# A change to a kernel

A Trainium2 kernel in raw Bass. Each change is traced through the code before it is run; then its result is given, and at the end why.

## The inputs

From the reference program:

~~~python
kernel_name = 'mk_adaln_d2_jaxref_r8_4f40ed'
~~~

The reference program's inputs, by name, type and shape:

~~~text
L0_attn_x: float32 [16, 512, 128]
L0_attn_w_attn: float32 [128, 384]
L0_attn_w_proj: float32 [128, 128]
L0_ffn_W_r: float32 [128, 128]
L0_ffn_W_k: float32 [128, 128]
L0_ffn_W_v: float32 [128, 128]
L0_ffn_mu_r: float32 [128]
L0_ffn_mu_k: float32 [128]
L0_c: float32 [16, 128]
L0_wmod: float32 [128, 768]
L1_attn_Wq: float32 [128, 128]
L1_attn_Wk: float32 [128, 128]
L1_attn_Wv: float32 [128, 128]
L1_attn_Wg: float32 [128, 128]
L1_attn_Wo: float32 [128, 128]
L1_attn_gn_w: float32 [128]
L1_attn_gn_b: float32 [128]
L1_ffn_Wqkv: float32 [384, 128]
L1_ffn_bqkv: float32 [384]
L1_ffn_Wo: float32 [128, 128]
L1_ffn_bo: float32 [128]
L1_ffn_g1: float32 [128]
L1_ffn_be1: float32 [128]
L1_ffn_g2: float32 [128]
L1_ffn_be2: float32 [128]
L1_ffn_Wg: float32 [8, 128]
L1_ffn_W1: float32 [8, 128, 512]
L1_ffn_b1: float32 [8, 512]
L1_ffn_W2: float32 [8, 512, 128]
L1_ffn_b2: float32 [8, 128]
L1_c: float32 [16, 128]
L1_wmod: float32 [128, 768]
~~~

## The kernel

This version passes the check below. Parts that the changes do not touch are left out, as marked.

~~~python
from contextlib import ExitStack
import concourse.bass as bass
from concourse import mybir
F32 = mybir.dt.float32
I32 = mybir.dt.int32
U32 = mybir.dt.uint32
ALU = mybir.AluOpType
ACT = mybir.ActivationFunctionType
AX = mybir.AxisListType
B, T, C = 16, 512, 128
P = 128
TPB = T // P
NT = B * TPB
H, D = 16, 8
# ... lines 15 to 18 left out
E, DF = 8, 512
FC = DF // P
SLOTS = 71
CAP = B * T + P
TO, RS, MR, XO, GO = P, P + 1, P + 2, P + 3, 2 * P + 3
# ... lines 24 to 30 left out
def wait(e, sem, value):
    if isinstance(value, int) and value <= 0:
        return
    e.wait_ge(sem, value)
def prologue(nc, A, K):
    with ExitStack() as ctx:
        sb = lambda n, s, d=F32: ctx.enter_context(nc.sbuf_tensor(n, s, d))
        sem = lambda n: ctx.enter_context(nc.semaphore(n))
# ... lines 39 to 41 left out
        raw = sb("raw", [P, 12, P])
# ... lines 43 to 53 left out
        mod_ps, mod_done, gate_done = sem("mod_ps"), sem("mod_done"), sem("gate_done")
# ... lines 55 to 57 left out
        bo_ps, vrep, zset, stats = sem("bo_ps"), sem("vrep"), sem("zset"), sem("stats0")
# ... lines 59 to 70 left out
        with nc.Block() as block:
            @block.sync
            def _(sp):
# ... lines 74 to 85 left out
            def _(act):
# ... lines 87 to 114 left out
            def _(pe):
# ... lines 116 to 154 left out
            def _(pool):
# ... lines 156 to 162 left out
            def _(v):
                count = [0]
                def link(ins):
                    count[0] += 1
                    ins.then_inc(chain, 1)
                    v.wait_ge(chain, count[0])
# ... lines 169 to 174 left out
                def x_stats(n):
                    if n % 16 == 0:
                        v.wait_ge(K.x_in[n // 16], 16)
                    tile_stats(v, K, K.X, n, stats)
# ... lines 179 to 203 left out
def finish_stats_vector(v, K, var_ready, std_ready, rstd_ready, part=0, n=slice(0, NT)):
# ... lines 205 to 219 left out
def finish_stats_scalar(act, K, var_ready, std_ready, rstd_ready, part=0, n=slice(0, NT)):
# ... lines 221 to 223 left out
def tile_stats(v, K, x, n, done):
    v.bn_stats(K.bn[:, ds(n, 1), :].rearrange("p a f -> p (a f)"), x[:, ds(n, 1), :].rearrange("p a f -> p (a f)"))\
     .then_inc(done, 1)
def attention(nc, A, K, layer):
# ... lines 228 to 231 left out
    with ExitStack() as ctx:
        sb = lambda n, s, d=F32: ctx.enter_context(nc.sbuf_tensor(f"a{layer}_{n}", s, d))
        sem = lambda n: ctx.enter_context(nc.semaphore(f"a{layer}_{n}"))
# ... lines 235 to 263 left out
        var_ready, std_ready, rstd_ready = sem("var"), sem("std"), sem("rstd")
        half_done, tab_in = sem("half_done"), sem("tab_in")
        xn_ready, xn_T, hT_ready = sem("xn_ready"), sem("xn_T"), sem("hT_ready")
        qkv_ps, v_ready, e_ready, qk_ready = sem("qkv_ps"), sem("v_ready"), sem("e_ready"), sem("qk_ready")
        ones_set, relu_done = sem("ones_set"), sem("relu_done")
# ... lines 269 to 274 left out
        aff_done, sq_done, var_done, sd_done = sem("aff_done"), sem("sq_done"), sem("var_done"), sem("sd_done")
# ... lines 276 to 288 left out
        def act_normalise(act, b, t):
            wait(act, xn_T, 4 * b - 3 + t)
            act.activation(xn[:, t, :], tile(K.X, 4 * b + t), ACT.Identity, bias=column(K.nmr, 4 * b + t),
                           scale=column(K.rstd, 4 * b + t)).then_inc(xn_ready, 1)
# ... lines 293 to 298 left out
        def act_modulate(act, b):
# ... lines 300 to 303 left out
            act.activation(hT[:, :], pT[:, :], ACT.Identity, bias=column(K.mod[:, sh, :], b),
                           scale=column(K.mod[:, scl, :], b)).then_inc(hT_ready, 1)
# ... lines 306 to 416 left out
        def act_yT(act, b, t):
# ... lines 418 to 422 left out
            else:
                wait(act, yT_ready, m)
                act.activation(yaff[:, :], pI[:, YT:YT + P], ACT.Identity, bias=K.cols[:, GN_B:GN_B + 1],
                               scale=K.cols[:, GN_W:GN_W + 1]).then_inc(aff_done, 1)
# ... lines 427 to 453 left out
        def vec_sum(v, b, t):
# ... lines 455 to 457 left out
            rows = D
            if t > 0:
                v.wait_ge(inter_ready, 3 * b + t)
                rows = D + 1
# ... lines 462 to 530 left out
        def act_batch(act, b, half, last=False, more=True):
# ... lines 532 to 553 left out
        def vec_batch(v, b, last=False):
            for t in range(TPB):
                before, out, done = near(b, t, -1), near(b, t, -3), near(b, t, -4)
# ... lines 557 to 578 left out
        def pool_batch(pool, b, half, last=False):
# ... lines 580 to 588 left out
        with nc.Block() as block:
            @block.tensor
            def _(pe):
# ... lines 592 to 611 left out
            def _(act):
# ... lines 613 to 639 left out
            def _(v):
# ... lines 641 to 669 left out
            def _(pool):
# ... lines 671 to 684 left out
            def _(sp):
# ... lines 686 to 697 left out
                if layer == 1:
                    by_batch = A["xs"].rearrange("(t p b) f -> b p t f", p=P, t=TPB)
                    by_group = A["xs"].rearrange("(g n p) f -> g p n f", p=P, n=4)
                    with sp.Fori(0, B - 1) as b:
                        sp.wait_ge(x_done, 4 * b + 4)
                        sp.dma_start(by_batch[ds(b, 1), :, :, :].rearrange("o p t f -> (o p) t f"),
                                     K.X[:, ds(4 * b, 4), :]).then_inc(x_out, 16)
                    for t in range(TPB):
                        sp.wait_ge(x_done, 4 * (B - 1) + t + 1)
                        sp.dma_start(by_batch[B - 1, :, t, :], K.X[:, 4 * (B - 1) + t, :]).then_inc(x_out, 16)
                        if t == 0:
                            sp.wait_ge(x_out, 16 * B)
                            for g in range(4):
                                sp.dma_start(K.X[:, 4 * g:4 * g + 4, :], by_group[g]).then_inc(x_back, 16)
# ... lines 712 to 714 left out
def token_shift_ffn(nc, A, K):
    with ExitStack() as ctx:
        sb = lambda n, s, d=F32: ctx.enter_context(nc.sbuf_tensor(f"f_{n}", s, d))
        sem = lambda n: ctx.enter_context(nc.semaphore(f"f_{n}"))
# ... lines 719 to 723 left out
        var_ready, std_ready, rstd_ready = sem("var"), sem("std"), sem("rstd")
# ... lines 725 to 738 left out
        def act_normalise(act, b):
            for t in range(TPB):
                wait(act, xn_T, 4 * b - 3 + t)
                act.activation(xn[:, t, :], K.X[:, ds(4 * b + t, 1), :].rearrange("p a f -> p (a f)"), ACT.Identity,
                               bias=K.nmr[:, ds(4 * b + t, 1)], scale=K.rstd[:, ds(4 * b + t, 1)]).then_inc(xn_ready, 1)
        def act_h(act, b, p):
            act.wait_ge(xn_T, 4 * b + 4)
            wait(act, xr_ready, b - 1)
            act.activation(h[:, p, 1:T + 1], pT[p][:, :], ACT.Identity, bias=K.mod[:, SB0, ds(b, 1)],
                           scale=K.mod[:, CB0, ds(b, 1)]).then_inc(h_ready, 1)
# ... lines 749 to 758 left out
        def vec_mix(v, b, p):
            v.wait_ge(d_ready, b + 1)
            wait(v, k_ps, b - 1)
            v.scalar_tensor_tensor(out=xk[:, p, :], in0=d[:, p, :], scalar=K.cols[:, MU_K:MU_K + 1],
                                   in1=h[:, p, 0:T], op0=ALU.mult, op1=ALU.add).then_inc(xk_ready, 1)
            wait(v, r_ps, b - 1)
            v.scalar_tensor_tensor(out=xr[:, p, :], in0=d[:, p, :], scalar=K.cols[:, MU_R:MU_R + 1],
                                   in1=h[:, p, 0:T], op0=ALU.mult, op1=ALU.add).then_inc(xr_ready, 1)
# ... lines 767 to 795 left out
        def vec_gate(v, b, p):
# ... lines 797 to 799 left out
            v.tensor_tensor(vm[:, p, :], pV[p][:, :], sg[:, p, :], ALU.mult).then_inc(vm_ready, 1)
        def vec_stats(v, b):
            for t in range(TPB):
                tile_stats(v, K, K.X, 4 * b + t, bn_done)
        def vec_residual(v, b, p):
            v.wait_ge(vm_ready, b + 1)
            x = K.X[:, ds(4 * b, 4), :].rearrange("p a f -> p (a f)")
            v.tensor_tensor(x, vm[:, p, :], x, ALU.add).then_inc(x_done, 1)
        def pe_rows(pe):
            pe.wait_ge(prep_set, 2)
            for e in range(E):
                at = 32 * (e % 4)
                pe.matmul(pV[e // 4][at:at + 32, :], be1[:, 0:32], K.w1[:, e, 0:DF], start=True, stop=True,
# ... lines 813 to 819 left out
        def pe_columns(pe):
# ... lines 821 to 829 left out
            for i, w in enumerate((W_FQ, W_FK, W_FV)):
                mm = pe.matmul(bias_ps[i], K.W[:, w, :], bo_col[:, :], start=True, stop=True)
            mm.then_inc(prep_ps, 1)
        def vec_columns(v):
# ... lines 834 to 838 left out
            v.tensor_copy(K.c8[:, :], c8_ps).then_inc(prep_done, 1)
            for i, to in enumerate((BQ, BK)):
                v.tensor_tensor(K.cols[:, to:to + 1], K.cols[:, to:to + 1], bias_ps[i][:, 0:1], ALU.subtract).then_inc(prep_done, 1)
            v.tensor_scalar(K.cols[:, BVO:BVO + 1], bias_ps[2][:, 0:1], -1.0, None, ALU.mult).then_inc(prep_done, 1)
# ... lines 843 to 866 left out
        def act_step(act, s, p):
# ... lines 868 to 887 left out
        def run(e, step, between=None):
            step(e, 0, 0)
            if between:
                between(e)
            step(e, 1, 1)
            with e.Fori(1, B // 2 - 2) as i:
                step(e, 2 * i, 0)
                step(e, 2 * i + 1, 1)
            for s in range(B - 4, B + 1):
                step(e, s, s % 2)
        with nc.Block() as block:
            @block.tensor
            def _(pe):
# ... lines 901 to 904 left out
                run(pe, pe_step, between=pe_router)
            @block.scalar
            def _(act):
                finish_stats_scalar(act, K, var_ready, std_ready, rstd_ready)
# ... lines 909 to 913 left out
                run(act, act_step)
            @block.vector
            def _(v):
                v.memset(h[:, :, 0:1], 0.0).then_inc(col_zero, 1)
                finish_stats_vector(v, K, var_ready, std_ready, rstd_ready)
# ... lines 919 to 921 left out
                run(v, vec_step, between=vec_router)
# ... lines 923 to 925 left out
            def _(pool):
                pool.tensor_copy(be1[:, :], K.cols[:, BE1:BE1 + 1].to_broadcast([P, P])).then_inc(prep_set, 1)
                pool.tensor_scalar(wg1[:, :], K.wg8[:, :], K.cols[:, G1:G1 + 1], None, ALU.mult).then_inc(prep_set, 1)
                b2 = K.w1[:, :, DF + FC:]
                pool.wait_ge(rstd_ready, 2)
                pool.tensor_tensor(b2, b2, K.rows[:, 1, :].unsqueeze(1).to_broadcast([P, E, P]), ALU.add).then_inc(b2_done, 1)
                pool.tensor_tensor(K.tab[:, 0, :], K.tab[:, 0, :], K.bo[:, :], ALU.add).then_inc(b2_done, 1)
                pool.wait_ge(col_zero, 1)
                pool_diff(pool, 0, 0)
                run(pool, pool_step)
            @block.sync
            def _(sp):
# ... lines 938 to 940 left out
def attend_and_route(nc, A, K, slot_row, expert):
    G = NT // 4
    UG, RG, VG = 7, 6, 5
    with ExitStack() as ctx:
        sb = lambda n, s, d=F32: ctx.enter_context(nc.sbuf_tensor(f"m_{n}", s, d))
        sem = lambda n: ctx.enter_context(nc.semaphore(f"m_{n}"))
        pb = lambda n: ctx.enter_context(nc.psum_tensor(f"m_{n}", [P, 512], F32))
        pT, pq, pk, pS, pO = (pb(n) for n in ("pT", "pq", "pk", "pS", "pO"))
        rows_ps = ctx.enter_context(nc.psum_tensor("m_rows_ps", [P, 3 * 512], F32))
        four = lambda at: rows_ps[:, at:at + 4 * PE_].rearrange("p (t f) -> p t f", f=PE_)
# ... lines 951 to 957 stand in the diff
        kc, kx = sb("kc", [P, 2, 4 * P]), K.kx
        v_ = sb("v", [P, VG, 4, PE_])
        sm, ex, pn = (sb(n, [P, 16, 32]) for n in ("sm", "ex", "pn"))
        mx, sm_sum = sb("mx", [P, 16]), sb("sum", [P, 16])
        mask = sb("mask", [2, P + 32], mybir.dt.bfloat16)
        pc, ax = sb("pc", [P, 2, 16, 32]), K.ax
        oT = sb("oT", [P, 4 * P])
        x_in = [sem(f"x_in{g}") for g in range(G)]
        stats, var_ready, std_ready, rstd_ready = sem("stats"), sem("var"), sem("std"), sem("rstd")
# ... lines 967 to 972 left out
        o_ps, oT_ready, w_ps, u_ready, bn_done = sem("o_ps"), sem("oT_ready"), sem("w_ps"), sem("u_ready"), sem("bn_done")
        gate_done, xb_ready, mask_ready, lg_ready = sem("gate_done"), sem("xb_ready"), sem("mask_ready"), sem("lg_ready")
        before, ones, steps = (sb(n, [P, P]) for n in ("before", "ones", "steps"))
        tie, caps, ids = sb("tie", [P, E]), sb("caps", [P, E]), sb("ids", [P, NT])
        c8, ubn = K.c8, sb("ubn", [P, 4, 6])
        uln, umv, pick, raw = sb("uln", [P, 8]), sb("umv", [P, 16, 2]), sb("pick", [P, 8, E]), sb("raw", [P, 16, E])
        gb = sb("gb", [P, P])
        best, posf = sb("best", [P, 8]), sb("posf", [P, 8])
        hot, upto, reset = (sb(n, [P, E, 9]) for n in ("hot", "upto", "reset"))
        dest = sb("dest", [P, 2, 8], U32)
        filled, count_, fill, ends, spare = (K.X[:, 7, E * i:E * i + E] for i in range(5))
        fill_i, fill_t, pad_at = (sb(n, [P, E], I32) for n in ("fill_i", "fill_t", "pad_at"))
        beyond = K.X[:, 0:5, :].rearrange("p a f -> p (a f)")[:, 0:SLOTS * E].rearrange("p (j e) -> p j e", e=E)
        pad = K.X[:, 8:12, :].rearrange("p a f -> p (a f)")[:, 0:ROW]
        expf, jump = K.X[:, 5, 0:SLOTS], K.X[:, 6, 0:SLOTS]
        scaled = sem("scaled")
        tab_in = sem("tab_in")
        ln_ready, uln_ready = sem("ln"), sem("uln")
        chain, hot_ready, pos_ps, pos_read, dest_ready = (sem("chain"), sem("hot_ready"), sem("pos_ps"), sem("pos_read"),
                                                          sem("dest_ready"))
        var_done, place_done, rstd_done, mr_done, sum_ps = (sem("var_done"), sem("place_done"), sem("rstd_done"),
                                                            sem("mr_done"), sem("sum_ps"))
        ones_set, gate_in, pads_out, pads_ready = sem("ones_set"), sem("gate_in"), sem("pads_out"), sem("pads_ready")
# ... lines 996 to 1014 stand in the diff
            v.wait_ge(var_ready, 5 * part + 2)
            v.scalar_tensor_tensor(out=K.std[:, n], in0=K.diff[:, n], scalar=P / 4.0, in1=K.diff[:, n],
                                   op0=ALU.mult, op1=ALU.mult).then_inc(var_ready, 1)
# ... lines 1018 to 1029 stand in the diff
        def pool_scale(pool, g):
            pool.wait_ge(xn_ready, 4 * g + 4)
            wait(pool, h_T, g - UG + 1)
            wait(pool, u_ready, g - UG + 1)
            pool.tensor_tensor(U[:, held(g), :], xn[:, :, :], over(K.tab[:, 1, :]), ALU.mult).then_inc(h1_ready, 1)
        def pool_h(pool, g):
            pool.wait_ge(h1_ready, g + 1)
            pool.tensor_tensor(U[:, held(g), :], U[:, held(g), :], over(K.tab[:, 0, :]), ALU.add).then_inc(h_ready, 1)
        def pool_xb(pool, g):
            pool.wait_ge(xn_ready, 4 * g + 4)
            pool.wait_ge(gate_done, 1)
            x = K.X[:, ds(4 * g, 4), :]
            pool.tensor_tensor(x, x, over(gb[:, :]), ALU.add).then_inc(xb_ready, 1)
# ... lines 1043 to 1058 left out
        def pe_v(pe, g):
            wait(pe, u_ready, g - 3)
            wait(pe, lg_ready, g - 3)
            wait(pe, pos_read, (g - 5) // 2)
# ... lines 1063 to 1066 left out
        def act_q(act, g):
            act.wait_ge(q_ps, g + 1)
            wait(act, s_ps, g - 1)
            act.activation(qT[:, g % 2, :], pq[:, :], ACT.Identity, bias=K.cols[:, BQ:BQ + 1]).then_inc(q_ready, 1)
        def act_k(act, g):
# ... lines 1072 to 1074 left out
            act.activation(kc[:, g % 2, :], pk[:, :], ACT.Identity, bias=K.cols[:, BK:BK + 1]).then_inc(kc_ready, 1)
        def sp_kx(sp, g):
            sp.wait_ge(kc_ready, g + 1)
            wait(sp, s_ps, g - 1)
            for hd in range(FH):
                rows = slice(32 * hd, 32 * hd + 32)
                sp.dma_start(kx[rows, g % 2, hd, :], kc[rows, g % 2, :]).then_inc(kx_in[g % 2], 16)
        def act_v(act, g):
            act.wait_ge(v_ps, g + 1)
            wait(act, o_ps, g - VG + 1)
            wait(act, lg_ready, g - VG + 1)
            act.activation(v_[:, g % VG, :, :], pv, ACT.Copy).then_inc(v_ready, 1)
        def pe_scores(pe, g):
# ... lines 1088 to 1091 left out
            pe.matmul(pS[:, :], mask[:, 0:P], mask[:, P:].unsqueeze(1).to_broadcast([2, 16, 32]), start=True, stop=False,
# ... lines 1093 to 1095 left out
            for t in range(4):
                for c in range(4):
                    at = t * P + 32 * c
                    mm = pe.matmul(pS[32 * c:32 * c + 32, t * P:(t + 1) * P].rearrange("p (h s) -> p h s", h=FH),
                                   qT[:, g % 2, at:at + 32], kx[:, g % 2, :, at:at + 32], start=False, stop=True,
                                   skip_group_check=True)
            mm.then_inc(s_ps, 1)
        def vec_max(v, g):
            v.wait_ge(s_ps, g + 1)
            v.tensor_reduce(mx[:, :], pS[:, :].rearrange("p (a s) -> p a s", s=32), AX.X, ALU.max).then_inc(mx_ready, 1)
        def vec_shift(v, g):
            v.wait_ge(mx_ready, g + 1)
            wait(v, ex_ready, g)
            v.tensor_tensor(sm[:, :, :], pS[:, :].rearrange("p (a s) -> p a s", s=32),
                            mx[:, :].unsqueeze(2).to_broadcast([P, 16, 32]), ALU.subtract).then_inc(sm_ready, 1)
        def act_exp(act, g):
            act.wait_ge(sm_ready, g + 1)
            wait(act, pn_ready, g)
            act.activation(flat(ex), flat(sm), ACT.Exp, scale=float(FD) ** -0.5).then_inc(ex_ready, 1)
        def vec_total(v, g):
            v.wait_ge(ex_ready, g + 1)
            wait(v, rc_ready, g)
            v.tensor_reduce(sm_sum[:, :], ex[:, :, :], AX.X, ALU.add).then_inc(sum_ready, 1)
# ... lines 1119 to 1124 left out
        def vec_probs(v, g):
            v.wait_ge(rc_ready, g + 1)
            wait(v, pc_ready, g)
            v.tensor_tensor(pn[:, :, :], ex[:, :, :], rc.unsqueeze(2).to_broadcast([P, 16, 32]),
                            ALU.mult).then_inc(pn_ready, 1)
# ... lines 1130 to 1134 left out
        def sp_ax(sp, g):
            sp.wait_ge(pc_ready, g + 1)
            wait(sp, o_ps, g - 1)
            for c in range(4):
                rows = slice(32 * c, 32 * c + 32)
                sp.dma_start(ax[rows, g % 2, c, :], pc[rows, g % 2, :, :].rearrange("p a s -> p (a s)"))\
                  .then_inc(ax_in[g % 2], 16)
        def pe_values(pe, g):
# ... lines 1143 to 1145 left out
            for t in range(4):
                for hd in range(FH):
                    at = t * P + 32 * hd
                    mm = pe.matmul(pO[32 * hd:32 * hd + 32, t * P:(t + 1) * P].rearrange("p (c s) -> p c s", c=4),
                                   v_[:, g % VG, t, 32 * hd:32 * hd + 32], ax[:, g % 2, :, at:at + 32],
                                   start=True, stop=True, skip_group_check=True)
            mm.then_inc(o_ps, 1)
        def act_o(act, g):
            act.wait_ge(o_ps, g + 1)
            wait(act, w_ps, g)
            act.activation(oT[:, :], pO[:, :], ACT.Identity, bias=K.cols[:, BVO:BVO + 1]).then_inc(oT_ready, 1)
        def pe_out(pe, g):
            pe.wait_ge(oT_ready, g + 1)
            pe.wait_ge(v_ready, min(g + 4, G))
            wait(pe, u_ready, g)
            wait(pe, lg_ready, g)
            for t in range(4):
                mm = pe.matmul(pU[:, t, :], oT[:, t * P:(t + 1) * P], K.wo[:, :], start=True, stop=True)
            mm.then_inc(w_ps, 1)
        def vec_u(v, g):
            v.wait_ge(w_ps, g + 1)
            v.wait_ge(h_ready, g + 1)
            if g >= RG:
                v.wait_ge(rows_out[g % RG], 64 * (g // RG))
            v.tensor_tensor(S[:, ring(g), 0:P], pU[:, :, 0:P], U[:, held(g), :], ALU.add).then_inc(u_ready, 1)
        def vec_logits(v, g):
            v.wait_ge(w_ps, g + 1)
            v.wait_ge(v_ready, g + 1)
            wait(v, hot_ready, g // 2 - 1)
            v.tensor_tensor(raw[:, 4 * (g % 4):4 * (g % 4) + 4, :], pU[:, :, P:], v_[:, g % VG, :, P:], ALU.add)\
             .then_inc(lg_ready, 1)
        def vec_stats(v, g):
            v.wait_ge(u_ready, g + 1)
            wait(v, var_done, 4 * g)
            for t in range(4):
                v.bn_stats(ubn[:, t, :], S[:, 4 * (g % RG) + t, 0:P]).then_inc(bn_done, 1)
            v.tensor_copy(S[:, ring(g), TO], ids[:, 4 * g:4 * g + 4]).then_inc(place_done, 1)
        def vec_var(v, g):
            v.wait_ge(bn_done, 4 * g + 4)
            wait(v, uln_ready, g // 2 - 1)
            wait(v, mr_done, g // 2 - 1)
# ... lines 1187 to 1245 stand in the diff
                .then_inc(rows_out[g % RG], 16)
        def act_scale_w1(act, e):
            act.activation(K.w1[:, e, 0:DF], K.w1[:, e, 0:DF], ACT.Identity, scale=K.cols[:, G1:G1 + 1]).then_inc(scaled, 1)
        def there(g):
            return 0 <= g < G
        def pe_step(pe, s):
            if there(s):
                pe_scores(pe, s)
            if there(s + 2):
                pe_qk(pe, s + 2)
                pe_v(pe, s + 2)
            if there(s - 1):
                pe_values(pe, s - 1)
            if there(s + 3):
# ... lines 1260 to 1267 stand in the diff
            if there(s + 2):
                act_q(act, s + 2)
                act_k(act, s + 2)
            if there(s):
# ... lines 1272 to 1309 stand in the diff
                    pool_row(pool, s - 5, 0)
                pool.wait_ge(s_ps, min(s + 1, G))
                if there(s + 3):
                    pool_xb(pool, s + 3)
                if there(s - 5):
# ... lines 1315 to 1321 stand in the diff
                pool_row(pool, s - 5, 0)
            if there(s + 4):
                pool_scale(pool, s + 4)
            if there(s - 5):
                pool_row(pool, s - 5, 1)
            if there(s + 4):
                pool_h(pool, s + 4)
            if there(s - 5):
                pool_row(pool, s - 5, 2)
# ... lines 1331 to 1334 left out
        def even(g):
            return there(g) and g % 2 == 0
        def run(e, step, before={}):
            for s in range(-4, G + 5):
                if s in before:
                    before[s]()
                step(e, s)
        with nc.Block() as block:
            @block.sync
            def _(sp):
                xs = A["xs"].rearrange("(g n p) f -> g p n f", p=P, n=4)
                for g in range(4, G):
                    sp.dma_start(K.X[:, 4 * g:4 * g + 4, :], xs[g]).then_inc(x_in[g], 16)
                sp.dma_start(before[:, :], A["k_before"]).then_inc(tab_in, 16)
                sp.dma_start(caps[:, :], A["k_caps"]).then_inc(tab_in, 16)
                sp.dma_start(steps[:, :], A["k_steps"]).then_inc(tab_in, 16)
                sp.dma_start(tie[:, :], A["k_tie"]).then_inc(tab_in, 16)
                sp.dma_start(ids[:, :], A["k_ids"]).then_inc(tab_in, 16)
                def sp_xb(sp, g):
                    sp.wait_ge(xb_ready, g + 1)
                    if g >= RG:
                        sp.wait_ge(rows_out[g % RG], 64 * (g // RG))
                    sp.dma_start(S[:, ring(g), XO:GO], K.X[:, 4 * g:4 * g + 4, :]).then_inc(xb_in[g % RG], 16)
# ... lines 1358 to 1361 left out
                        sp_xb(sp, s - 2)
                    if there(s):
                        sp_ax(sp, s)
                run(sp, sp_step)
                sp.wait_ge(pads_ready, 3)
                for e in range(0, E, 2):
                    write_pad(sp, e)
                sp.wait_ge(pads_out, 16 * (E + SLOTS - NT))
                sp.wait_ge(tab_in, 5 * 16)
# ... lines 1371 to 1383 stand in the diff
            @block.vector
            def _(v):
                count = [0]
                def link(ins):
# ... lines 1388 to 1412 stand in the diff
                    v.memset(pad, 0.0).then_inc(pads_ready, 1)
# ... lines 1414 to 1420 stand in the diff
                link(v.scalar_tensor_tensor(out=count_, in0=caps[:, :], scalar=-float(P), in1=filled,
                                            op0=ALU.mult, op1=ALU.add))
                link(v.tensor_scalar(fill_i[:, :], count_, float(P - 1), None, ALU.add))
                link(v.tensor_scalar(fill_t[:, :], fill_i[:, :], 7, 7, ALU.logical_shift_right, ALU.logical_shift_left))
                link(v.tensor_copy(fill, fill_t[:, :]))
                link(v.tensor_tensor_scan(ends, ones[:, 0:E], fill, 0.0, ALU.mult, ALU.add))
                link(v.tensor_scalar(spare, fill, -1.0, float(CAP), ALU.mult, ALU.add))
                link(v.tensor_tensor(beyond, ends.unsqueeze(1).to_broadcast([P, SLOTS, E]),
                                     steps[:, 0:SLOTS].unsqueeze(2).to_broadcast([P, SLOTS, E]), ALU.is_le))
                link(v.tensor_reduce(expf, beyond, AX.X, ALU.add))
                link(v.tensor_scalar(expf, expf, float(E - 1), None, ALU.min))
                link(v.tensor_copy(expert[:, :], expf))
                link(v.tensor_tensor(beyond, beyond, spare.unsqueeze(1).to_broadcast([P, SLOTS, E]),
                                     ALU.mult))
                link(v.tensor_reduce(jump, beyond, AX.X, ALU.add))
                link(v.tensor_tensor(slot_row[:, :], jump, steps[:, 0:SLOTS], ALU.add))
            @block.gpsimd
            def _(pool):
                pool.tensor_copy(mask[:, :], K.mask[:, :]).then_inc(mask_ready, 1)
                pool.memset(ones[:, :], 1.0).then_inc(ones_set, 1)
                run(pool, pool_step)
                for i in range(RG):
                    pool.wait_ge(rows_out[i], 64 * ((G - 1 - i) // RG + 1))
def run_experts(nc, A, K, slot_row, expert, out):
    ROWS = 20
    with ExitStack() as ctx:
        sb = lambda n, s, d=F32: ctx.enter_context(nc.sbuf_tensor(f"x_{n}", s, d))
        sem = lambda n: ctx.enter_context(nc.semaphore(f"x_{n}"))
# ... lines 1449 to 1451 left out
        place = sb("place", [P, SLOTS], U32)
# ... lines 1453 to 1462 left out
        half = FC // 2 * P
# ... lines 1464 to 1468 left out
        def sp_rows(sp, j):
            at = sp.value_load(slot_row[0:1, j:j + 1], min_val=0, max_val=E * CAP + P * (SLOTS - NT - 1))
# ... lines 1471 to 1474 left out
            sp.dma_start(yl[:, j % ROWS, :], A["ys"][ds(at, P), :]).then_inc(y_in[j % ROWS], 16)
        def act_yn(act, j):
# ... lines 1477 to 1480 left out
            act.activation(yn[:, j % 6, :], yl[:, r, 0:P], ACT.Identity, bias=yl[:, r, MR:MR + 1],
                           scale=yl[:, r, RS:RS + 1]).then_inc(yn_ready, 1)
# ... lines 1483 to 1497 left out
        def vec_yg(v, j):
            v.wait_ge(yn_ready, j + 1)
            wait(v, u_ready, j - 3)
            v.tensor_tensor(yb[:, j % 4, :], yn[:, j % 6, :], K.rows[:, 0, :], ALU.mult).then_inc(yg_ready, 1)
# ... lines 1502 to 1514 left out
        def act_h(act, j):
            act.wait_ge(h_ps, j + 1)
            wait(act, z_ps, j - 1)
            for c in range(2):
                a = act.activation(hT[:, j % 2, c * P:(c + 1) * P], pA[j % 2][:, c * P:(c + 1) * P], ACT.Relu,
                                   bias=w1[:, j % 4, DF + c:DF + c + 1])
            a.then_inc(h_act, 1)
        def vec_h(v, j):
            v.wait_ge(h_ps, j + 1)
            wait(v, z_ps, j - 1)
            for c in range(2):
                a = v.tensor_scalar(hT[:, j % 2, half + c * P:half + (c + 1) * P], pB[j % 2][:, c * P:(c + 1) * P],
# ... lines 1527 to 1545 left out
        def vec_mv(v, r):
            v.wait_ge(bn_ready, min(4 * r + 4, SLOTS))
            wait(v, sd_ready, r - 1)
            wait(v, tm_ready, 4 * (r - 1))
            for s in range(min(4, SLOTS - 4 * r)):
                v.bn_aggr(mv[:, r % 2, s, :], bn[:, s, :]).then_inc(mv_ready, 1)
        def act_sd(act, r):
            act.wait_ge(mv_ready, min(4 * r + 4, SLOTS))
            wait(act, rs_ready, r)
            act.activation(sd[:, :], mv[:, r % 2, :, 1], ACT.Sqrt, bias=K.eps[:, 0:1]).then_inc(sd_ready, 1)
# ... lines 1556 to 1559 left out
        def vec_tm(v, j):
            r, s = j // 4, j % 4
            v.wait_ge(mv_ready, min(4 * r + 4, SLOTS))
            y_arrived(v, j)
            wait(v, o_ready, j - 1)
            v.scalar_tensor_tensor(out=tm[:, j % 2, :], in0=u[:, j % 8, :], scalar=mv[:, r % 2, s, 0:1],
                                   in1=yl[:, j % ROWS, GO:], op0=ALU.subtract, op1=ALU.mult).then_inc(tm_ready, 1)
        def vec_o(v, j):
# ... lines 1568 to 1572 left out
            v.scalar_tensor_tensor(out=o[:, s, :], in0=tm[:, j % 2, :], scalar=rs[:, r % 2, s:s + 1],
                                   in1=yl[:, j % ROWS, XO:GO], op0=ALU.mult, op1=ALU.add).then_inc(o_ready, 1)
        def pool_places(pool, r):
            n, at = min(4, SLOTS - 4 * r), 4 * r % ROWS
            for j in range(4 * r, 4 * r + n):
                y_arrived(pool, j)
            pool.tensor_copy(place[:, 4 * r:4 * r + n], yl[:, at:at + n, TO]).then_inc(place_ready, 1)
# ... lines 1580 to 1585 left out
        with nc.Block() as block:
            @block.gpsimd
            def _(pool):
# ... lines 1589 to 1593 left out
                for s in range(4):
                    pool.wait_ge(z_out[s], 16 * ((SLOTS + 3 - s) // 4))
            @block.sync
            def _(sp):
# ... lines 1598 to 1600 left out
            def _(pe):
# ... lines 1602 to 1612 left out
            def _(act):
# ... lines 1614 to 1633 left out
            def _(v):
# ... lines 1635 to 1697 left out
    K = Kept()
    with ExitStack() as ctx:
        sb = lambda n, s, d=F32: ctx.enter_context(nc.sbuf_tensor(n, s, d))
        sem = lambda n: ctx.enter_context(nc.semaphore(n))
        K.X = sb("X", [P, NT, P])
        K.bn, K.diff, K.var, K.std = sb("bn", [P, NT, 6]), sb("diff", [P, NT]), sb("var", [P, NT]), sb("std", [P, NT])
        K.rstd, K.nmr, K.eps = sb("rstd", [P, NT]), sb("nmr", [P, NT]), sb("eps", [P, 1])
        K.ident, K.utri = sb("ident", [P, P]), sb("utri", [P, P])
        K.W = sb("W", [P, 11, P])
        K.wg8, K.cols, K.mod, K.tab = sb("wg8", [P, E]), sb("cols", [P, 10]), sb("mod", [P, 6, B]), sb("tab", [P, 3, P])
        K.gw = sb("gw", [P, P])
        K.bo, K.rows, K.mask = sb("bo", [P, P]), sb("rows", [P, 4, P]), sb("mask", [2, P + 32])
        K.kx, K.ax = sb("kx", [P, 2, FH, 4 * P]), sb("ax", [P, 2, 4, 4 * P])
        K.wv, K.wo, K.c8 = sb("wv", [P, PE_]), sb("wo", [P, PE_]), sb("c8", [P, E])
        K.w1, K.w2 = sb("w1", [P, E, DF + FC + P]), sb("w2", [P, E, FC, P])
        K.x_in = [sem(f"x_in{g}") for g in range(4)]
# ... lines 1714 to 1727 left out
def clear_semaphores(nc):
    released = sorted(nc.released_uncleared_semaphores)
    with nc.Block() as block:
        @block.gpsimd
        def _(pool):
# ... lines 1733 to 1756 left out
~~~

## The check

Each version is built for the chip and then run in the instruction-level simulator with its race detector on. The run must end, and the outputs must be finite and agree with the reference within bounds. A version can fail by a data race, a semaphore race, a deadlock, NaN or inf, wrong values, a read of memory that it has not written, or a refusal by the build. The simulator fills memory that was never written with NaN and refuses most reads of bytes that still belong to an earlier tile.

## Change 1, to the kernel above

~~~diff
--- before.py
+++ after.py
@@ -951,7 +951,10 @@
         pv, pU = four(512 - 3 * PE_), four(1024 - PE_)
         pos, sums = rows_ps[:, 0:8 * E].rearrange("p (e n) -> p e n", e=E), rows_ps[:, 8 * E:9 * E]
         rc, lg, first = pS[:, 0:16], pS[:, 64:64 + 8 * E].rearrange("p (n e) -> p n e", e=E), pS[:, 128:136]
-        half = lambda r: slice(8 * (r % 2), 8 * (r % 2) + 8)
+        unit = lambda g: g // 2 if g < G - 2 else g - G // 2 + 1
+        groups = lambda r: [2 * r, 2 * r + 1] if r < G // 2 - 1 else [r + G // 2 - 1]
+        tiles = lambda r: 4 * len(groups(r))
+        span = lambda r, n: slice(4 * (groups(r)[0] % n), 4 * (groups(r)[0] % n) + tiles(r))
         xn = sb("xn", [P, 4, P])
         U, S = sb("U", [P, 4 * UG, P]), sb("S", [P, 4 * RG, ROW])
         hT, qT = sb("hT", [P, 4 * P]), sb("qT", [P, 2, 4 * P])
@@ -996,19 +999,20 @@
         xb_in, rows_out = [sem(f"xb_in{i}") for i in range(RG)], [sem(f"rows_out{i}") for i in range(RG)]
         flat = lambda t: t[:, :, :].rearrange("p a b -> p (a b)")
         over = lambda row: row.unsqueeze(1).to_broadcast([P, 4, P])
-        by_e = lambda t: t.unsqueeze(2).to_broadcast([P, 8, E])
+        by_e = lambda t, n: t.unsqueeze(2).to_broadcast([P, n, E])
         ring = lambda g: slice(4 * (g % RG), 4 * (g % RG) + 4)
-        pair = lambda r: slice(8 * (r % (RG // 2)), 8 * (r % (RG // 2)) + 8)
+        pair = lambda r: span(r, RG)
+        half = lambda r: span(r, 4)
         held = lambda g: slice(4 * (g % UG), 4 * (g % UG) + 4)
-        PARTS = [(-3, 2, 4), (-2, 4, 6), (1, 6, 10), (4, 10, 16)]
-        x_groups = {-3: [2, 3], -2: [4, 5], -1: [6, 7], 0: [8], 1: [9], 2: [10, 11], 3: [12, 13], 4: [14, 15]}
+        PARTS = {-4: (0, 2, 4), -3: (1, 4, 6), -1: (2, 6, 10), 3: (3, 10, 16)}
+        x_groups = {-4: [2, 3], -3: [4, 5], -2: [6, 7], -1: [8, 9], 1: [10, 11], 2: [12, 13], 3: [14, 15]}
+        part_of = lambda k: (PARTS[k][0], slice(4 * PARTS[k][1], 4 * PARTS[k][2]))
         def act_stats(act, part, n):
             act.wait_ge(var_ready, 5 * part + 4)
             act.activation(K.std[:, n], K.var[:, n], ACT.Ln, bias=K.eps[:, 0:1], scale=1.0 / P).then_inc(ln_ready, 1)
             act.wait_ge(ln_ready, part + 1)
             act.activation(K.rstd[:, n], K.std[:, n], ACT.Exp, scale=-0.5).then_inc(std_ready, 1)
-            act.wait_ge(rstd_ready, part + 1)
-        def vec_x_stats(v, part, n):
+        def vec_x_var(v, part, n):
             mean0, m20, mean1, m21 = (K.bn[:, n, i] for i in (1, 2, 4, 5))
             v.tensor_tensor(K.diff[:, n], mean0, mean1, ALU.subtract).then_inc(var_ready, 1)
             v.tensor_tensor(K.var[:, n], m20, m21, ALU.add).then_inc(var_ready, 1)
@@ -1018,12 +1022,14 @@
             v.wait_ge(var_ready, 5 * part + 3)
             v.tensor_tensor(K.var[:, n], K.var[:, n], K.std[:, n], ALU.add).then_inc(var_ready, 1)
             v.tensor_tensor(K.diff[:, n], mean0, mean1, ALU.add).then_inc(var_ready, 1)
+        def vec_x_offset(v, part, n):
             v.wait_ge(std_ready, part + 1)
             v.wait_ge(var_ready, 5 * part + 5)
             v.scalar_tensor_tensor(out=K.nmr[:, n], in0=K.diff[:, n], scalar=-0.5, in1=K.rstd[:, n],
                                    op0=ALU.mult, op1=ALU.mult).then_inc(rstd_ready, 1)
         def act_xn(act, g):
             wait(act, h1_ready, g)
+            wait(act, rstd_ready, sum(1 for _, lo, hi in PARTS.values() if g >= lo))
             for t in range(4):
                 act.activation(xn[:, t, :], K.X[:, ds(4 * g + t, 1), :].rearrange("p a f -> p (a f)"), ACT.Identity,
                                bias=K.nmr[:, ds(4 * g + t, 1)], scale=K.rstd[:, ds(4 * g + t, 1)]).then_inc(xn_ready, 1)
@@ -1187,59 +1193,67 @@
             for t in range(4):
                 v.bn_aggr(umv[:, 4 * (g % 4) + t, :], ubn[:, t, :]).then_inc(var_done, 1)
         def act_rstd(act, r):
-            act.wait_ge(var_done, 8 * r + 8)
-            act.activation(uln[:, :], umv[:, half(r), 1], ACT.Ln, bias=K.eps[:, 0:1]).then_inc(uln_ready, 1)
+            n = tiles(r)
+            act.wait_ge(var_done, 4 * groups(r)[-1] + 4)
+            wait(act, rstd_done, r)
+            act.activation(uln[:, 0:n], umv[:, half(r), 1], ACT.Ln, bias=K.eps[:, 0:1]).then_inc(uln_ready, 1)
             act.wait_ge(uln_ready, r + 1)
-            act.activation(S[:, pair(r), RS], uln[:, :], ACT.Exp, scale=-0.5).then_inc(rstd_done, 1)
+            act.activation(S[:, pair(r), RS], uln[:, 0:n], ACT.Exp, scale=-0.5).then_inc(rstd_done, 1)
         def vec_choose(v, link, r):
-            ties = tie[:, :].unsqueeze(1).to_broadcast([P, 8, E])
-            v.wait_ge(lg_ready, 2 * r + 2)
+            n = tiles(r)
+            ties = tie[:, :].unsqueeze(1).to_broadcast([P, n, E])
+            lgn, mine = lg[:, 0:n, :], hot[:, :, 1:1 + n].rearrange("p e n -> p n e")
+            v.wait_ge(lg_ready, groups(r)[-1] + 1)
             v.wait_ge(rstd_done, r + 1)
             wait(v, pos_ps, r)
             v.wait_ge(sm_ready, min(2 * r + 5, G))
+            if r == G // 2 - 1:
+                link(v.memset(hot[:, :, 5:9], 0.0))
             v.scalar_tensor_tensor(out=S[:, pair(r), MR], in0=umv[:, half(r), 0], scalar=-1.0, in1=S[:, pair(r), RS],
                                    op0=ALU.mult, op1=ALU.mult).then_inc(mr_done, 1)
-            link(v.tensor_tensor(lg, raw[:, half(r), :], by_e(S[:, pair(r), RS]), ALU.mult))
-            link(v.tensor_tensor(lg, lg, c8[:, :].unsqueeze(1).to_broadcast([P, 8, E]), ALU.add))
-            link(v.tensor_reduce(best[:, :], lg, AX.X, ALU.max))
-            link(v.tensor_tensor(lg, lg, by_e(best[:, :]), ALU.is_ge))
-            link(v.tensor_tensor(lg, lg, ties, ALU.mult))
-            link(v.tensor_reduce(first, lg, AX.X, ALU.max))
-            link(v.tensor_tensor(hot[:, :, 1:9].rearrange("p e n -> p n e"), ties, by_e(first), ALU.is_equal))
+            link(v.tensor_tensor(lgn, raw[:, half(r), :], by_e(S[:, pair(r), RS], n), ALU.mult))
+            link(v.tensor_tensor(lgn, lgn, c8[:, :].unsqueeze(1).to_broadcast([P, n, E]), ALU.add))
+            link(v.tensor_reduce(best[:, 0:n], lgn, AX.X, ALU.max))
+            link(v.tensor_tensor(lgn, lgn, by_e(best[:, 0:n], n), ALU.is_ge))
+            link(v.tensor_tensor(lgn, lgn, ties, ALU.mult))
+            link(v.tensor_reduce(first[:, 0:n], lgn, AX.X, ALU.max))
+            link(v.tensor_tensor(mine, ties, by_e(first[:, 0:n], n), ALU.is_equal))
             v.tensor_tensor_scan(upto[:, :, :].rearrange("p e n -> p (e n)"), reset[:, :, :].rearrange("p e n -> p (e n)"),
                                  hot[:, :, :].rearrange("p e n -> p (e n)"), 0.0, ALU.mult, ALU.add).then_inc(hot_ready, 1)
         def pe_rank(pe, r):
             pe.wait_ge(hot_ready, r + 1)
+            wait(pe, pos_read, r)
             if r == 0:
                 pe.wait_ge(tab_in, 5 * 16)
                 pe.wait_ge(ones_set, 1)
             pe.matmul(pos, before[:, :], hot[:, :, 1:9], start=True, stop=False)
             pe.matmul(pos, ones[:, :], upto[:, :, 0:8], start=False, stop=True).then_inc(pos_ps, 1)
         def vec_dest(v, link, r):
+            n, at = tiles(r), 4 * (groups(r)[0] % 2)
             v.wait_ge(pos_ps, r + 1)
             wait(v, hot_ready, r + 1)
-            v.tensor_tensor(pick[:, :, :], pos.rearrange("p e n -> p n e"), hot[:, :, 1:9].rearrange("p e n -> p n e"), ALU.mult)\
-             .then_inc(pos_read, 1)
+            v.tensor_tensor(pick[:, 0:n, :], pos[:, :, 0:n].rearrange("p e n -> p n e"),
+                            hot[:, :, 1:1 + n].rearrange("p e n -> p n e"), ALU.mult).then_inc(pos_read, 1)
             v.wait_ge(pos_read, r + 1)
-            link(v.tensor_reduce(posf[:, :], pick[:, :, :], AX.X, ALU.add))
-            if r >= 2:
-                for g in (2 * r - 4, 2 * r - 3):
-                    v.wait_ge(rows_out[g % RG], 64 * (g // RG + 1))
-            v.tensor_copy(dest[:, r % 2, :], posf[:, :]).then_inc(dest_ready, 1)
-            if r < G // 2 - 1:
+            link(v.tensor_reduce(posf[:, 0:n], pick[:, 0:n, :], AX.X, ALU.add))
+            for g in groups(r):
+                if g >= 4:
+                    v.wait_ge(rows_out[(g - 4) % RG], 64 * ((g - 4) // RG + 1))
+            v.tensor_copy(dest[:, groups(r)[0] // 2 % 2, at:at + n], posf[:, 0:n]).then_inc(dest_ready, 1)
+            if r < G // 2:
                 link(v.tensor_copy(hot[:, :, 0], upto[:, :, 8]))
         def write_pad(q, e):
             at = q.value_load(pad_at[0:1, e:e + 1], min_val=0, max_val=E * CAP - P)
             q.dma_start(A["ys"][ds(at, P), :], pad).then_inc(pads_out, 16)
         def pool_row(pool, g, t):
             if t == 0:
-                pool.wait_ge(dest_ready, g // 2 + 1)
+                pool.wait_ge(dest_ready, unit(g) + 1)
                 pool.wait_ge(place_done, g + 1)
-                pool.wait_ge(rstd_done, g // 2 + 1)
-                pool.wait_ge(mr_done, g // 2 + 1)
+                pool.wait_ge(rstd_done, unit(g) + 1)
+                pool.wait_ge(mr_done, unit(g) + 1)
                 pool.wait_ge(u_ready, g + 1)
                 pool.wait_ge(xb_in[g % RG], 16 * (g // RG + 1))
-                pool.wait_ge(gate_in, 16)
+                pool.wait_ge(gate_in, 16 * min(g + 1, RG))
             at = 4 * (g % 2) + t
             pool.indirect_dma_start(out=A["ys"], out_offset=bass.IndirectOffsetOnAxis(ap=dest[:, g // 2 % 2, at:at + 1], axis=0),
                                     in_=S[:, 4 * (g % RG) + t, :], in_offset=None, bounds_check=E * CAP - 1, oob_is_err=False)\
@@ -1260,8 +1274,10 @@
                 pe_T(pe, s + 3)
             if there(s - 1):
                 pe_out(pe, s - 1)
-            if even(s - 4):
+            if even(s - 4) and s < G:
                 pe_rank(pe, (s - 4) // 2)
+            if G - 1 <= s <= G + 1:
+                pe_rank(pe, s - 9)
         def act_step(act, s):
             if there(s + 4):
                 act_xn(act, s + 4)
@@ -1272,38 +1288,62 @@
                 act_exp(act, s)
             if there(s + 2):
                 act_v(act, s + 2)
+            if s == G - 1 or s == G:
+                act_rstd(act, s - 9)
             if there(s - 1):
                 act_o(act, s - 1)
             if there(s + 3):
                 act_hT(act, s + 3)
-            if even(s - 3):
+            if s in PARTS:
+                act_stats(act, *part_of(s))
+            if even(s - 3) and s < G - 1:
                 act_rstd(act, (s - 3) // 2)
+            if s > G:
+                act_rstd(act, s - 9)
             if 0 <= s < E:
                 act_scale_w1(act, s)
-            if s == 0:
-                act.dma_start(S[:, :, GO:], K.gw[:, :].unsqueeze(1).to_broadcast([P, 4 * RG, P])).then_inc(gate_in, 16)
-            if 0 < s <= SLOTS - NT:
-                at = E * CAP + P * (s - 1)
+            if 0 <= s < RG:
+                act.dma_start(S[:, ring(s), GO:], K.gw[:, :].unsqueeze(1).to_broadcast([P, 4, P])).then_inc(gate_in, 16)
+            if 0 <= s - RG < SLOTS - NT:
+                at = E * CAP + P * (s - RG)
                 act.dma_start(A["ys"][at:at + P, :], A["k_pad"]).then_inc(pads_out, 16)
+        def x_stats(v, s):
+            for g in x_groups.get(s, []):
+                if g >= 4:
+                    v.wait_ge(x_in[g], 16)
+                for n in range(4 * g, 4 * g + 4):
+                    tile_stats(v, K, K.X, n, stats)
         def vec_step(v, s, link):
             if there(s - 2):
                 vec_u(v, s - 2)
                 vec_logits(v, s - 2)
                 vec_stats(v, s - 2)
-            if even(s - 5):
+            if even(s - 5) and s < G:
                 vec_dest(v, link, (s - 5) // 2)
             if there(s):
                 vec_max(v, s)
                 vec_shift(v, s)
             if there(s - 2):
                 vec_var(v, s - 2)
-            if even(s - 4):
+            x_stats(v, s)
+            if s in PARTS:
+                v.wait_ge(stats, 4 * (PARTS[s][2] - 2))
+                vec_x_var(v, *part_of(s))
+            if even(s - 4) and s < G:
                 vec_choose(v, link, (s - 4) // 2)
             if there(s):
                 vec_total(v, s)
                 vec_reciprocal(v, s)
                 vec_probs(v, s)
                 vec_transpose(v, s)
+            if s in PARTS:
+                vec_x_offset(v, *part_of(s))
+            if s == G or s == G + 1:
+                vec_dest(v, link, s - 10)
+            if G - 1 <= s <= G + 1:
+                vec_choose(v, link, s - 9)
+            if s == G + 1:
+                vec_dest(v, link, s - 9)
         def pool_step(pool, s):
             if s >= G - 4:
                 if there(s - 5):
@@ -1315,7 +1355,7 @@
                     pool_row(pool, s - 5, 1)
                     pool.wait_ge(o_ps, min(s, G))
                     pool_row(pool, s - 5, 2)
-                    pool.wait_ge(w_ps, min(s, G))
+                    pool.wait_ge(w_ps, min(s, G - 1))
                     pool_row(pool, s - 5, 3)
                 return
             if there(s - 5):
@@ -1371,13 +1411,12 @@
             @block.tensor
             def _(pe):
                 run(pe, pe_step)
-                pe.wait_ge(pos_read, 8)
+                pe.wait_ge(pos_read, 9)
                 pe.matmul(sums, ones[:, :], upto[:, :, 8], start=True, stop=True).then_inc(sum_ps, 1)
             @block.scalar
             def _(act):
                 act.preload_act_table_set("natural_log_exp_and_others")
-                run(act, act_step, before={k: lambda part=part, lo=lo, hi=hi: act_stats(act, part, slice(4 * lo, 4 * hi))
-                    for part, (k, lo, hi) in enumerate(PARTS)})
+                run(act, act_step)
                 act.wait_ge(pads_ready, 3)
                 for e in range(1, E, 2):
                     write_pad(act, e)
@@ -1388,25 +1427,12 @@
                     count[0] += 1
                     ins.then_inc(chain, 1)
                     v.wait_ge(chain, count[0])
-                def x_stats(k):
-                    for g in x_groups.get(k, []):
-                        if g >= 4:
-                            v.wait_ge(x_in[g], 16)
-                        for n in range(4 * g, 4 * g + 4):
-                            tile_stats(v, K, K.X, n, stats)
-                    for part, (at, lo, hi) in enumerate(PARTS):
-                        if at == k:
-                            v.wait_ge(stats, 4 * (hi - 2))
-                            vec_x_stats(v, part, slice(4 * lo, 4 * hi))
-                def before_step(k):
-                    x_stats(k)
-                    if k == -4:
-                        v.tensor_tensor(gb[:, :], K.rows[:, 3, :], K.tab[:, 2, :], ALU.mult).then_inc(gate_done, 1)
-                    if k == 3:
-                        v.wait_ge(tab_in, 5 * 16)
-                        link(v.memset(reset[:, :, :], 1.0))
-                        link(v.memset(reset[:, :, 0:1], 0.0))
-                        link(v.tensor_copy(hot[:, :, 0], caps[:, :]))
+                v.tensor_tensor(gb[:, :], K.rows[:, 3, :], K.tab[:, 2, :], ALU.mult).then_inc(gate_done, 1)
+                def set_tables():
+                    v.wait_ge(tab_in, 5 * 16)
+                    link(v.memset(reset[:, :, :], 1.0))
+                    link(v.memset(reset[:, :, 0:1], 0.0))
+                    link(v.tensor_copy(hot[:, :, 0], caps[:, :]))
                 def after_step(k):
                     for g in range(3):
                         v.wait_ge(xb_in[g], 16)
@@ -1414,7 +1440,7 @@
                     v.wait_ge(pads_ready, 1)
                     v.memset(pad[:, TO:TO + 1], float(B * T)).then_inc(pads_ready, 1)
                 run(v, lambda v, s: vec_step(v, s, link),
-                    before={**{k: lambda k=k: before_step(k) for k in range(-4, 6)}, 12: lambda: after_step(12)})
+                    before={0: set_tables, 12: lambda: after_step(12)})
                 v.wait_ge(sum_ps, 1)
                 link(v.tensor_copy(filled, sums))
                 v.tensor_copy(pad_at[:, :], filled).then_inc(pads_ready, 1)
~~~

### Trace

1. Hunks in order.
- `half` is dropped. `unit`, `groups`, `tiles` and `span` split the last pair into two single-group units.
- `pair` and `half` become spans. `PARTS` is a dict, `x_groups` is retimed, and `vec_x_stats` splits into `vec_x_var` and `vec_x_offset`. The `rstd_ready` wait moves from `act_stats` to `act_xn`.
- `act_rstd`, `vec_choose` and `vec_dest` take n = 8 or 4 tiles (`uln`, `umv`, `S`, `lg` in bank `pS`, `hot`, `pick`, `dest`).
- `pool_row` waits on `unit(g)` and on `gate_in` at `16 * min(g + 1, RG)`.
- `pe_step`, `act_step` and `vec_step` get a new tail schedule. The gate fill of `S` becomes six DMAs, and the pad DMAs shift to steps 6 to 12.
- The pool's `w_ps` wait is lowered. The final `pos_read` wait becomes 9. `gb` and the tables are set up elsewhere.

2. Constants: NT = 16*4 = 64, so G = 16, RG = 6, SLOTS - NT = 7. Units 0..6 are pairs, `groups(7)` = [14], `groups(8)` = [15]. `unit(13)` = 6, `unit(14)` = 7, `unit(15)` = 8. `pair(7)` = 8:12 and `pair(8)` = 12:16 match `ring(14)` and `ring(15)`. `half(7)` = 8:12 and `half(8)` = 12:16 match 4*(g%4). The index maps agree.

3. Are the x statistics complete before use? Part 0 waits `stats` 8 (groups 2,3), part 1 waits 16, part 2 waits 32 at s=-1 (groups 2..9), part 3 waits 56 at s=3 (groups 2..15). Each equals 4*(hi-2). `act_xn` waits rstd_ready 0 for g=0,1, 1 for g=2,3, 2 for g=4,5, 3 for g=6..9 and 4 from g=10. Part 2's offset comes at vector step -1 and `act_xn(6)` at step 2; part 3's at step 3 and `act_xn(10)` at step 6. `pool_xb` changes X only after `xn_ready` 4g+4, which follows that part's offset and so its statistics. No unordered access here.

4. Can part 3 block at s=3? ScalarE runs `act_exp(3)`, `act_o(2)`, `act_hT(6)`, then `act_stats`, waiting var_ready 19. VectorE reaches that after `vec_shift(3)` and `vec_var(1)`, before `vec_total(3)`. `vec_x_offset` waits std_ready 4 only after `vec_transpose(3)`. No cycle. `act_rstd(0)` waits var_done 8, which `vec_var(1)` supplies.

5. Do the half-filled units leave bad data in `hot`? For r=7, `link(v.memset(hot[:, :, 5:9], 0.0))` follows `wait(v, pos_ps, r)` = 7, so rank 6 has read `hot`, and `vec_dest(6)` ran earlier at s=16. The scan then sees zeros in columns 5..8. Unit 8 rewrites only 1:5 after pos_ps 8. The carry copy runs for r<8, and `vec_dest(7)` precedes `vec_choose(8)`. `dest` uses index groups(r)[0]//2%2: unit 7 gives [1, 0:4], unit 8 gives [1, 4:8]. The pool's `at` is 0..3 for g=14 and 4..7 for g=15. They agree.

6. Now the gate fill. The old code had one DMA and waited 16. The new code issues, at s=0..5, `act.dma_start(S[:, ring(s), GO:], ...).then_inc(gate_in, 16)`, with no ScalarE wait on `gate_in` between them. The reader is `pool.wait_ge(gate_in, 16 * min(g + 1, RG))`. Group 0's row comes at pool step 5 and waits 16; group 1's waits 32; only from g=5 is the wait the full 96.

7. Could something order fill 0 ahead of the others? `pool_row(0, 0)` also waits dest_ready 1, reached in vector step 5. That vector step runs `vec_u(3)`, which needs w_ps 4 and so `act_o(3)` in ScalarE step 4. Fills 0 to 3 are therefore issued before the wait can pass, and nothing restrains fills 4 and 5. Up to 96 increments can serve a wait of 16. The Trainium skill's page "DMA: Bandwidth & Descriptors" states that completion is not FIFO per issuing engine, and that two DMAs in flight on one semaphore can fill each other's count; it asks for one semaphore per in-flight slot. So `gate_in` at 16 does not identify fill 0, and `S[:, 0:4, GO:]` may be read by the indirect DMA before it lands.

8. Does another wait close it? The row's others are `dest_ready`, `place_done`, `rstd_done`, `mr_done`, `u_ready` and `xb_in[g % RG]`. None is incremented by a gate fill. These printed multi-load waits are different: `tab_in` waits for all 5*16, `pads_out` for its total, and `x_in`, `xb_in`, `rows_out`, `y_in` have a semaphore per slot. The prefix wait stands as a semaphore race on every schedule.

9. Tail up to s=17. `act_rstd(6)` at s=15 waits var_done 56 from `vec_var(13)`, before `act_o(14)`; `vec_u(13)` needs w_ps 14 from `pe_out(13)` at step 14. It can advance. `act_rstd(7)` at s=16 waits 60, and `act_rstd(8)` at s=17 waits 64. Ranks 6, 7, 8 run at PE steps 15, 16, 17, giving pos_read 9, equal to the new final wait.

10. Tail beyond s=17. `run` covers `range(-4, G + 5)`, so s reaches 20, and `if s > G: act_rstd(act, s - 9)` has no upper bound. At s=18, r=9, `groups(9)` = [16], and the wait is `var_done` 4*16+4 = 68. `vec_var` gives 4 for each of 16 groups, 64 in all. ScalarE would stop there for ever. This is a certain hang, but about thirteen steps after the first gate wait.

11. Remaining places. `pool.wait_ge(w_ps, min(s, G - 1))` is only weaker; the row DMA's read of columns 0:P of `S` is covered by `u_ready`. The pad DMAs at s=6..12 are seven, at E*CAP+P*(0..6), and the total 16*(8+7) is unchanged. The `scores` waits guarding `lg` in `pS` are left out, so nothing is claimed of them.

12. Weighing: two faults stand. The shared `gate_in` with prefix waits is met first, at pool step 5. The unreachable `var_done` 68 is met at ScalarE step 18. With the race detector on, the expected first report is the semaphore race; if it accepted the prefix wait, the hang would follow.

Verdict before the run: it fails with a semaphore race (chance of passing: 2 in 100).

### Result

The version failed with a semaphore race.

~~~text
SemaphoreRace: Pool (I-8632) waits for semaphore $141 m_gate_in >= 16, which can be met by Activation (I-7039) (incremented it to 16) and also by Activation (I-7150) (incremented it to 80): on hardware the wait may pass after either.
~~~

## Trying a fix

Step 7 already found this: Pool waits for `m_gate_in` at 16, which Activation's fill raising it to 16, or another raising it to 80, can satisfy. Each ring slot needs its own count. Step 10's act_rstd(9), waiting for `var_done` 68, is bounded too.

~~~diff
--- before.py
+++ after.py
@@ -996,5 +996,6 @@
         var_done, place_done, rstd_done, mr_done, sum_ps = (sem("var_done"), sem("place_done"), sem("rstd_done"),
                                                             sem("mr_done"), sem("sum_ps"))
-        ones_set, gate_in, pads_out, pads_ready = sem("ones_set"), sem("gate_in"), sem("pads_out"), sem("pads_ready")
+        ones_set, pads_out, pads_ready = sem("ones_set"), sem("pads_out"), sem("pads_ready")
+        gate_in = [sem(f"gate_in{i}") for i in range(RG)]
         xb_in, rows_out = [sem(f"xb_in{i}") for i in range(RG)], [sem(f"rows_out{i}") for i in range(RG)]
         flat = lambda t: t[:, :, :].rearrange("p a b -> p (a b)")
@@ -1254,5 +1255,5 @@
                 pool.wait_ge(u_ready, g + 1)
                 pool.wait_ge(xb_in[g % RG], 16 * (g // RG + 1))
-                pool.wait_ge(gate_in, 16 * min(g + 1, RG))
+                pool.wait_ge(gate_in[g % RG], 16)
             at = 4 * (g % 2) + t
             pool.indirect_dma_start(out=A["ys"], out_offset=bass.IndirectOffsetOnAxis(ap=dest[:, g // 2 % 2, at:at + 1], axis=0),
@@ -1299,10 +1300,10 @@
             if even(s - 3) and s < G - 1:
                 act_rstd(act, (s - 3) // 2)
-            if s > G:
+            if s == G + 1:
                 act_rstd(act, s - 9)
             if 0 <= s < E:
                 act_scale_w1(act, s)
             if 0 <= s < RG:
-                act.dma_start(S[:, ring(s), GO:], K.gw[:, :].unsqueeze(1).to_broadcast([P, 4, P])).then_inc(gate_in, 16)
+                act.dma_start(S[:, ring(s), GO:], K.gw[:, :].unsqueeze(1).to_broadcast([P, 4, P])).then_inc(gate_in[s], 16)
             if 0 <= s - RG < SLOTS - NT:
                 at = E * CAP + P * (s - RG)
~~~

Each gate semaphore receives one fill of 16, so only that fill can release its slot's rows. Later rows in the slot reuse a count already reached. Five more semaphores are allocated, which likely fits. Bounding the tail leaves act_rstd(8) as the last unit, waiting for 64. The remaining risk is a left-out wait tuned to the old tail, or a race in the retimed statistics; passing is more likely than not. Chance of passing: 85 in 100.

The patched version passed the check.

The pass confirms the two mends, the `gate_in` list and the tail bound, together; neither was tested alone, and the patched version was not run on a chip. The `gate_in` list cures the race and keeps the six fills and the per-row waits, at the price of five more semaphores. "Each ring slot needs its own count" is too strong: a wait for the full 96 would also identify every fill. The `s == G + 1` bound removes the calls past r = 8, and no overlap is given up.

## Why change 1 failed

The deciding rule is that a wait for at least a count identifies the DMA increments that it counts only if every other one is ordered after the wait or after those increments. It comes from the semaphore, which holds a sum and not its sources. Before the change a single fill made 16 the full total.

A chip is exposed too. The Trainium skill's page "DMA: Bandwidth & Descriptors" describes such stand-in counts, seen on trn2 as stale reads. Row 0 could carry gate columns that have not landed; how often was not run.

The trace in hindsight. The verdict before the run was right. Steps 6, 7 and 8 are the deciding ones, and they hold.

The hang of step 10 recounts from the code, but it was not run, since the race stopped the check first. The patched version does not have it: `if s == G + 1` leaves only r = 8. Its pass also settles for the simulator the split units and the tail order of steps 5 and 9. Step 11 left the guard of `lg` open because its lines are not printed; the check reported nothing there.

To carry over. When one DMA is split into several on the same semaphore, check every wait below the full total: it tells which data has landed only if each fill that it does not count is ordered after the wait or after the completion of the fills that it counts. Where nothing gives that order, wait for the total or use one semaphore per fill. When a tail schedule is written with an open condition such as `s > G`, run it to the last s of the loop and compare each wait with the total supplied.
